# A change to a kernel

A Trainium2 kernel in raw Bass. Each change is traced through the code before it is run; then its result is given, and at the end why.

## The inputs

From the reference program:

~~~python
kernel_name = 'mk_adaln_attn_ffn_d1_seqx_r8_6bf23b'
~~~

The reference program's inputs, by name, type and shape:

~~~text
x: float32 [2, 512, 128]
cond_8: float32 [2, 8]
L0_cond_W_up: float32 [8, 256, 128]
L0_cond_b_up: float32 [8, 256]
L0_cond_W_gate: float32 [8, 256, 128]
L0_cond_b_gate: float32 [8, 256]
L0_cond_W_down: float32 [8, 128, 256]
L0_cond_b_down: float32 [8, 128]
L0_attn_Wq: float32 [128, 128]
L0_attn_bq: float32 [128]
L0_attn_Wk: float32 [128, 128]
L0_attn_bk: float32 [128]
L0_attn_Wv: float32 [128, 128]
L0_attn_bv: float32 [128]
L0_attn_Wo: float32 [128, 128]
L0_attn_bo: float32 [128]
L0_attn_conv_w: float32 [16, 16, 3]
L0_attn_conv_b: float32 [16]
L0_cond2_W_base: float32 [128, 128]
L0_cond2_b_base: float32 [128]
L0_cond2_As: float32 [8, 16, 128]
L0_cond2_Bs: float32 [8, 128, 16]
L0_ffn_wg: float32 [128, 8]
L0_ffn_w1: float32 [8, 128, 512]
L0_ffn_b1: float32 [8, 512]
L0_ffn_w2: float32 [8, 512, 128]
L0_ffn_b2: float32 [8, 128]
~~~

## The kernel

This version passes the check below.

~~~python
import numpy as np
import concourse.bass as bass
from concourse import mybir
from contextlib import ExitStack
B, S, C = 2, 512, 128
H, DH, TAPS = 16, 8, 3
E, HE, HID = 8, 256, 512
T = B * S
NT = T // 128
QT = S // 128
G = 4
NG = H // G
U = G * QT
RING = 8
AHEAD = 4
TURN = 6
STAGES = 10
AT_PE = {(0, 6): 0, (0, 8): 1, (0, 10): 2, (0, 12): 3, (0, 15): 6, (1, 2): 7, (NG - 1, 6): 4, (NG - 1, 9): 5}
AT_ACT = {(0, 7): 0, (0, 13): 3, (1, 3): 7, (NG - 1, 7): 4, (NG - 1, 10): 5}
AT_DVE = {(0, 9): 1, (0, 11): 2, (0, 13): 3, (1, 0): 6, (1, 1): 7, (1, 3): 8, (1, 5): 9, (NG - 1, 6): 10,
          (NG - 1, 8): 11, (NG - 1, 10): 5}
CAP = T // E
VW = 32
NJ = HID // 128
BQ, BK, BO, BB, CW = 0, 1, 2, 3, 4
CB = CW + H * TAPS
B1 = CB + H
WG = B1 + E * NJ
LW = WG + E
BV = LW + B
NCOLS = BV + C
WU, WGT, WD, EB = 0, HE, 2 * HE, 2 * HE + 2 * C
EW = EB + 5
ID, TRI, IO8, IP, IOTA = 0, 128, 256, 264, 272
NCONST = IOTA + E * CAP
def build(nc, cond, wexp, xT, wqkvo, lora, cols, b2row, w1, w2, consts, out):
    f32, f32r = mybir.dt.float32, mybir.dt.float32r
    u32 = mybir.dt.uint32
    ALU, ACT, AX = mybir.AluOpType, mybir.ActivationFunctionType, mybir.AxisListType
    with ExitStack() as ctx:
        def sb(name, shape, dt=f32):
            return ctx.enter_context(nc.sbuf_tensor(name, shape, dt))
        def sem(name):
            return ctx.enter_context(nc.semaphore(name))
        banks = [ctx.enter_context(nc.psum_tensor(n, [128, 512], f32))
                 for n in ("sc0", "sc1", "sc2", "sc3", "tp0", "tp1", "pvbank", "misc")]
        SC, TP, PV, MISC = banks[0:4], banks[4:6], banks[6], banks[7]
        FRONT = [banks[0:4], banks[4:8]]
        condS = sb("condS", [1, B * E])
        cmax = sb("cmax", [1, B * 8])
        cidx = sb("cidx", [1, B * 8], u32)
        we = sb("we", [128, B, EW])
        hb = sb("hb", [128, B, 2])
        xTs = sb("xTs", [128, T])
        wq = sb("wq", [128, 4, 128])
        lo_w = sb("lo_w", [128, 3, 128])
        bs = sb("bs", [128, B, 128])
        weff = sb("weff", [128, B, 128])
        col = sb("col", [128, NCOLS])
        b2s = sb("b2s", [128, E * C])
        w1s = sb("w1s", [128, E, HID])
        w2s = sb("w2s", [128, E, NJ, C])
        cst = sb("cst", [128, NCONST])
        ones = sb("ones", [128, 128])
        ones_r = sb("ones_r", [128, 128], f32r)
        tri_r = sb("tri_r", [128, 128], f32r)
        ident = cst[:, ID:ID + 128]
        RAW = sb("RAW", [128, S])
        yT = sb("yT", [128, B, S])
        Qh = sb("Qh", [128, B, S], f32r)
        Ql = sb("Ql", [128, B, S], f32r)
        Kp = sb("Kp", [128, B, S + 2])
        V = sb("V", [128, B, QT, H, DH])
        Vst = sb("Vst", [128, QT, G, VW])
        cwS = sb("cwS", [128, 2, TAPS])
        ta = sb("ta", [128, S])
        tc_ = sb("tc_", [128, S])
        td = sb("td", [128, 2, S])
        kc = sb("kc", [128, S])
        Pb = sb("Pb", [128, RING, S])
        kw, kv = Pb[:, RING - 1, :], Pb[:, RING - 2, :]
        Kh = sb("Kh", [128, 2, S], f32r)
        Kl = sb("Kl", [128, 2, S], f32r)
        spare = sb("spare", [128, 4])
        nbias = sb("nbias", [128, RING])
        PT = sb("PT", [128, G, QT, S])
        rec = sb("rec", [128, QT, 2, G // 2])
        O = sb("O", [128, QT, C])
        OT = sb("OT", [128, S])
        q32 = [RAW, OT]
        x1T, zT = yT[:, 0, :], yT[:, 1, :]
        X1 = sb("X1", [128, NT, C])
        Zh = sb("Zh", [128, NT, C], f32r)
        Zl = sb("Zl", [128, NT, C], f32r)
        lg = sb("lg", [128, QT, E])
        es = sb("es", [128, QT, E])
        eq = sb("eq", [128, QT, E])
        mask = sb("mask", [128, NT, E], f32r)
        r1 = sb("r1", [128, 7, QT])
        slot = sb("slot", [128, NT])
        gval = sb("gval", [128, NT])
        diag = sb("diag", [128, QT, 128], f32r)
        SR = sb("SR", [128, T])
        D = sb("D", [128, NT, T], f32r)
        EOh, EOl = Zh, Zl
        flat = PT[:, :, :, :].rearrange("p g k s -> p (g k s)")
        Ub = [[flat[:, (4 * b + i) * 512:(4 * b + i + 1) * 512] for i in range(2)] for b in range(B)]
        Tb = [[flat[:, (4 * b + 2 + i) * 512:(4 * b + 3 + i) * 512] for i in range(2)] for b in range(B)]
        Sb_ = [[flat[:, 4096 + (4 * b + i) * 512:4096 + (4 * b + i + 1) * 512] for i in range(2)] for b in range(B)]
        Hb = [[flat[:, 4096 + (4 * b + 2 + i) * 512:4096 + (4 * b + 3 + i) * 512] for i in range(2)] for b in range(B)]
        DT = flat[:, 0:1024]
        HT = [flat[:, 1024 + 512 * i:1536 + 512 * i].rearrange("p (j s) -> p j s", j=NJ) for i in range(2)]
        CT = flat[:, 2048:3072]
        OUT = flat[:, 3072:4096].rearrange("p (t m) -> p t m", t=NT)
        COMB = [[t[:, i, :] for t in (Qh, Ql, Kh, Kl) for i in range(2)],
                [D[:, e, 0:S] for e in range(E)]]
        EO = [ta, tc_]
        STAGE_BANK = [[MISC] * 8, [TP[0], SC[2], SC[3], TP[1], MISC, PV, SC[2], TP[0]]]
        names = """spare cond cmax cidx we0 we1 xt0 xt1 wq lora cols b2 w1 w2 cst outd
            hb bsc ones kpad vpad wefmm wefe
            mlp ut sm hm ymm yev qmm kmm vmm qev qhi qlo kev vev
            cw ac d kc hi lo sc mx ex tp evd eva vst pv raw
            otr rcp on o2t ote wo x1 xtr xte zmm zte ztr zhi zlo lgm nl nla esr nr msk cum rt
            slt dg srm sre disp0 dsp dtea dted onr k0 kl0 eo hmm heva hevd eom eoh eol dt2 cmb ctea cted ftr fo""".split()
        s = {n: sem("s_" + n) for n in names}
        block = ctx.enter_context(nc.Block())
        @block.sync
        def _(sp):
            sp.dma_start(condS[:, :], cond).then_inc(s["cond"], 16)
            sp.dma_start(xTs[:, 0:S], xT[:, 0:S]).then_inc(s["xt0"], 16)
            sp.wait_ge(s["cidx"], B)
            for b in range(B):
                e = sp.value_load(cidx[0:1, 8 * b:8 * b + 1], min_val=0, max_val=E - 1)
                sp.dma_start(we[:, b:b + 1, :], wexp[bass.ds(e, 1), :, :].rearrange("e p n -> p e n"))\
                    .then_inc(s[f"we{b}"], 16)
                if b == 0:
                    sp.dma_start(xTs[:, S:T], xT[:, S:T]).then_inc(s["xt1"], 16)
            sp.dma_start(cst[:, :], consts).then_inc(s["cst"], 16)
            sp.dma_start(w1s[:, :, :], w1).then_inc(s["w1"], 16)
            sp.dma_start(w2s[:, :, :, :], w2).then_inc(s["w2"], 16)
            sp.dma_start(b2s[:, :], b2row).then_inc(s["b2"], 16)
            rows = out.rearrange("(t p) c -> p t c", p=128)
            for t, end in ((0, 3), (3, 6), (6, NT)):
                sp.wait_ge(s["fo"], end)
                sp.dma_start(rows[:, t:end, :], OUT[:, t:end, :]).then_inc(s["outd"], 16)
            sp.wait_ge(s["outd"], 16 * 3)
        @block.gpsimd
        def _(pool):
            pool.memset(ones[:, :], 1.0).then_inc(s["ones"], 1)
            for b in range(B):
                pool.memset(Kp[:, b, 0:1], 0.0).then_inc(s["kpad"], 1)
                pool.memset(Kp[:, b, S + 1:S + 2], 0.0).then_inc(s["kpad"], 1)
            pool.memset(Vst[:, :, :, DH:DH + 1], 1.0).then_inc(s["vpad"], 1)
            pool.memset(Vst[:, :, :, DH + 1:VW], 0.0).then_inc(s["vpad"], 1)
            pool.wait_ge(s["cols"], 16)
            def fetch_taps(hd, o, n):
                src = col[:, CW + TAPS * o:CW + TAPS * (o + 1)] if isinstance(o, int) else \
                    col[:, bass.ds(CW + TAPS * o, TAPS)]
                if not isinstance(hd, int) or hd > 1:
                    pool.wait_ge(s["d"], hd - 1)
                pool.tensor_copy(cwS[:, n, :], src).then_inc(s["cw"], 1)
            def low_half(hd, n):
                pool.wait_ge(s["cw"], hd + 2)
                pool.wait_ge(s["hi"], hd + 1)
                pool.tensor_tensor(Kl[:, n, :], kc[:, :], Kh[:, n, :].bitcast(f32), ALU.subtract)\
                    .then_inc(s["lo"], 1)
            def outer_taps(hd, b, n):
                pool.tensor_scalar(ta[:, :], Kp[:, b, 0:S], cwS[:, n, 0:1], 1.0, ALU.mult, ALU.mult)\
                    .then_inc(s["ac"], 1)
                pool.tensor_scalar(tc_[:, :], Kp[:, b, 2:S + 2], cwS[:, n, 2:3], 1.0, ALU.mult, ALU.mult)\
                    .then_inc(s["ac"], 1)
                pool.wait_ge(s["ac"], 2 * hd)
                if not isinstance(hd, int) or hd >= 2:
                    pool.wait_ge(s["kc"], hd - 1)
                pool.tensor_tensor(td[:, n, :], ta[:, :], tc_[:, :], ALU.add).then_inc(s["d"], 1)
            pool.wait_ge(s["kpad"], 2 * B)
            fetch_taps(1, 1, 1)
            pool.wait_ge(s["cw"], 1)
            pool.wait_ge(s["kev"], 1)
            outer_taps(1, 0, 1)
            fetch_taps(2, 2, 0)
            pool.wait_ge(s["cw"], 2)
            outer_taps(2, 0, 0)
            fetch_taps(3, 3, 1)
            low_half(1, 1)
            outer_taps(3, 0, 1)
            pool.wait_ge(s["kev"], 2)
            def group(b, g):
                for j in range(G):
                    hd = H * b + G * g + j
                    o = G * g + j + 4
                    over = isinstance(g, int) and o >= H
                    if isinstance(g, int) and hd + 4 >= B * H:
                        if hd + 2 < B * H:
                            pool.wait_ge(s["hi"], hd + 3)
                            pool.tensor_tensor(Kl[:, j % 2, :], kc[:, :], Kh[:, j % 2, :].bitcast(f32),
                                               ALU.subtract).then_inc(s["lo"], 1)
                        continue
                    fetch_taps(hd + 4, o - H if over else o, j % 2)
                    low_half(hd + 2, j % 2)
                    outer_taps(hd + 4, b + 1 if over else b, j % 2)
            for b in range(B):
                with pool.Fori(0, NG - 1) as g:
                    group(b, g)
                group(b, NG - 1)
        @block.scalar
        def _(act):
            act.dma_start(col[:, :], cols).then_inc(s["cols"], 16)
            act.dma_start(lo_w[:, :, :], lora).then_inc(s["lora"], 16)
            act.dma_start(wq[:, :, :], wqkvo).then_inc(s["wq"], 16)
            act.wait_ge(s["spare"], 1)
            act.activation(spare[:, 2:3], spare[:, 0:1], ACT.Copy).then_inc(s["ex"], 1)
            act.activation(spare[:, 3:4], spare[:, 1:2], ACT.Copy).then_inc(s["eva"], 1)
            for b in range(B):
                act.wait_ge(s["hb"], b + 1)
                for i in range(2):
                    act.wait_ge(s["mlp"], 4 * b + i + 1)
                    act.activation(Ub[b][i], FRONT[b][i][:, :], ACT.Identity, bias=hb[:, b, i:i + 1], scale=0.5)\
                        .then_inc(s["ut"], 1)
                    act.activation(Tb[b][i], FRONT[b][i][:, :], ACT.Tanh, bias=hb[:, b, i:i + 1], scale=0.5)\
                        .then_inc(s["ut"], 1)
            def y(b):
                act.wait_ge(s["ymm"], b + 1)
                act.activation(yT[:, b, :], FRONT[b][0][:, :], ACT.Identity, bias=we[:, b, EB + 4:EB + 5])\
                    .then_inc(s["yev"], 1)
            def keys(b):
                act.wait_ge(s["kmm"], b + 1)
                act.activation(Kp[:, b, 1:S + 1], FRONT[b][1][:, :], ACT.Identity, bias=col[:, BK:BK + 1])\
                    .then_inc(s["kev"], 1)
            def high_queries(b):
                act.wait_ge(s["qev"], b + 1)
                act.activation(Qh[:, b, :], q32[b][:, :], ACT.Copy).then_inc(s["qhi"], 1)
            def high_first(hd):
                act.wait_ge(s["kc"], hd + 1)
                act.activation(Kh[:, hd, :], kc[:, :], ACT.Copy).then_inc(s["hi"], 1)
            y(0)
            y(1)
            keys(0)
            high_queries(0)
            high_first(0)
            keys(1)
            high_first(1)
            def high_half(hd, n):
                act.wait_ge(s["kc"], hd + 1)
                act.wait_ge(s["sc"], QT * (hd - 1))
                act.activation(Kh[:, n, :], kc[:, :], ACT.Copy).then_inc(s["hi"], 1)
            def exp(n, k):
                act.wait_ge(s["mx"], n + 2)
                act.activation(Pb[:, k, :], Pb[:, k, :], ACT.Exp, bias=nbias[:, k:k + 1], scale=-1.0)\
                    .then_inc(s["ex"], 1)
            def stage_values(b, g):
                act.wait_ge(s["pv"], 2 * (NG * b + g) + 1)
                src = V[:, b, :, bass.ds(G * g, G), :] if not isinstance(g, int) else \
                    V[:, b, :, G * g:G * g + G, :]
                act.activation(Vst[:, :, :, 0:DH], src, ACT.Copy).then_inc(s["vst"], 1)
            def after(b, k):
                tiles = slice(QT * b, QT * (b + 1))
                bank = STAGE_BANK[b][k]
                by_token = bank[:, :].rearrange("p (t m) -> p t m", t=QT)
                if k == 0:
                    act.wait_ge(s["o2t"], b + 1)
                    act.activation(OT[:, :], bank[:, :], ACT.Copy).then_inc(s["ote"], 1)
                elif k == 3:
                    act.wait_ge(s["nl"], b + 1)
                    act.activation(es[:, :, :], lg[:, :, :], ACT.Exp).then_inc(s["nla"], 1)
                elif k == 4:
                    act.wait_ge(s["xtr"], b + 1)
                    act.activation(X1[:, tiles, :], by_token, ACT.Copy).then_inc(s["xte"], 1)
                elif k == 5:
                    act.wait_ge(s["ztr"], b + 1)
                    act.activation(Zh[:, tiles, :], by_token, ACT.Copy).then_inc(s["zhi"], 1)
                elif k == 7:
                    act.wait_ge(s["srm"], b + 1)
                    act.activation(SR[:, S * b:S * (b + 1)], bank[:, :], ACT.Copy).then_inc(s["sre"], 1)
            def unit(b, g, u):
                n = U * (NG * b + g) + u
                hd = H * b + G * g + u // QT
                if b == 1 and isinstance(g, int) and (g, u) in AT_ACT:
                    after(0, AT_ACT[g, u])
                if u % 2 == 1:
                    act.wait_ge(s["tp"], n + 2)
                    act.activation(PT[:, u // QT % G, :, (u % QT) * 128:(u % QT + 1) * 128],
                                   TP[1][:, :].rearrange("p (k q) -> p k q", k=QT), ACT.Copy)\
                        .then_inc(s["eva"], 1)
                if not isinstance(g, int) or n + AHEAD < U * NG * B:
                    exp(n + AHEAD, (u + AHEAD) % RING)
                if u % QT == 0 and (not isinstance(g, int) or hd + 2 < B * H):
                    high_half(hd + 2, (u // QT) % 2)
                if u == 5:
                    stage_values(b, g)
            for k in range(AHEAD):
                exp(k, k)
            for u in range(TURN):
                if u == 1:
                    high_queries(1)
                elif u == 5:
                    act.wait_ge(s["vev"], B)
                    act.wait_ge(s["vpad"], 2)
                unit(0, 0, u)
            act.wait_ge(s["ones"], 1)
            act.wait_ge(s["cst"], 16)
            act.activation(ones_r[:, :], ones[:, :], ACT.Copy).then_inc(s["onr"], 1)
            act.activation(tri_r[:, :], cst[:, TRI:TRI + 128], ACT.Copy).then_inc(s["onr"], 1)
            with act.Fori(0, NG - 1) as g:
                for u in range(TURN, U + TURN):
                    unit(0, g + u // U, u % U)
            for u in range(TURN, U):
                unit(0, NG - 1, u)
            for u in range(U + TURN):
                unit(1, u // U, u % U)
            with act.Fori(1, NG - 1) as g:
                for u in range(TURN, U + TURN):
                    unit(1, g + u // U, u % U)
            for u in range(TURN, U):
                unit(1, NG - 1, u)
            for k in (0, 4, 3, 5):
                after(1, k)
            act.wait_ge(s["dsp"], 1)
            act.activation(DT[:, 0:512], SC[0][:, :], ACT.Copy).then_inc(s["dtea"], 1)
            def hidden(e):
                act.wait_ge(s["hmm"], e + 1)
                if e >= 2:
                    act.wait_ge(s["eom"], e - 1)
                for j in range(NJ):
                    act.activation(HT[0][:, j, :], SC[2][:, j * 128:(j + 1) * 128], ACT.Relu,
                                   bias=col[:, B1 + NJ * e + j:B1 + NJ * e + j + 1]).then_inc(s["heva"], 1)
            after(1, 7)
            hidden(0)
            for e in range(E):
                if e % 2 == 1 and e + 1 < E:
                    hidden(e + 1)
                act.wait_ge(s["eo"], e + 1)
                act.activation(EOh[:, e, :], EO[e % 2][:, 0:C], ACT.Copy).then_inc(s["eoh"], 1)
            act.wait_ge(s["cmb"], 1)
            act.activation(CT[:, 0:512], PV[:, :], ACT.Copy).then_inc(s["ctea"], 1)
        @block.vector
        def _(dve):
            dve.memset(nbias[:, 0:1], 0.0).then_inc(s["evd"], 1)
            dve.memset(nbias[:, 1:2], 0.0).then_inc(s["raw"], 1)
            dve.memset(nbias[:, 2:3], 0.0).then_inc(s["mx"], 1)
            dve.memset(nbias[:, 3:4], 0.0).then_inc(s["on"], 1)
            dve.memset(spare[:, 0:2], 0.0).then_inc(s["spare"], 1)
            dve.wait_ge(s["cond"], 16)
            for b in range(B):
                dve.max(cmax[:, 8 * b:8 * b + 8], condS[:, E * b:E * b + E]).then_inc(s["cmax"], 1)
            for b in range(B):
                dve.wait_ge(s["cmax"], b + 1)
                dve.max_index(cidx[:, 8 * b:8 * b + 8], cmax[:, 8 * b:8 * b + 8],
                              condS[:, E * b:E * b + E]).then_inc(s["cidx"], 1)
            dve.wait_ge(s["lora"], 16)
            dve.wait_ge(s["cols"], 16)
            for b in range(B):
                dve.tensor_scalar(bs[:, b, :], lo_w[:, 1, :], col[:, LW + b:LW + b + 1], 2.0,
                                  ALU.mult, ALU.mult).then_inc(s["bsc"], 1)
            for b in range(B):
                dve.wait_ge(s[f"we{b}"], 16)
                dve.tensor_scalar(hb[:, b, :], we[:, b, EB:EB + 2], 0.5, None, ALU.mult).then_inc(s["hb"], 1)
                dve.wait_ge(s["wefmm"], B)
                dve.tensor_tensor(weff[:, b, :], MISC[:, b * C:(b + 1) * C], lo_w[:, 2, :], ALU.add)\
                    .then_inc(s["wefe"], 1)
            def middle_tap(hd, b, o, n):
                at = CW + TAPS * o + 1
                w = col[:, at:at + 1] if isinstance(o, int) else col[:, bass.ds(at, 1)]
                dve.wait_ge(s["d"], hd)
                if isinstance(hd, int) and hd == 1:
                    dve.wait_ge(s["kl0"], 1)
                else:
                    dve.wait_ge(s["lo"], hd - 1)
                dve.scalar_tensor_tensor(kc[:, :], Kp[:, b, 1:S + 1], w, td[:, n, :], ALU.mult, ALU.add)\
                    .then_inc(s["kc"], 1)
            for b in range(B):
                for i in range(2):
                    dve.wait_ge(s["ut"], 4 * b + 2 * i + 2)
                    dve.scalar_tensor_tensor(Sb_[b][i], Tb[b][i], 1.0, Ub[b][i], ALU.add, ALU.mult)\
                        .then_inc(s["sm"], 1)
                for i in range(2):
                    dve.wait_ge(s["sm"], 2 * b + i + 1)
                    dve.wait_ge(s["mlp"], 4 * b + 3 + i)
                    dve.scalar_tensor_tensor(Hb[b][i], FRONT[b][2 + i][:, :], we[:, b, EB + 2 + i:EB + 3 + i],
                                             Sb_[b][i], ALU.add, ALU.mult).then_inc(s["hm"], 1)
            def queries(b):
                dve.wait_ge(s["qmm"], b + 1)
                dve.tensor_scalar(q32[b][:, :], FRONT[b][2][:, :], col[:, BQ:BQ + 1], -float(DH) ** -0.5,
                                  ALU.add, ALU.mult).then_inc(s["qev"], 1)
            def low_queries(b):
                dve.wait_ge(s["qhi"], b + 1)
                dve.tensor_tensor(Ql[:, b, :], q32[b][:, :], Qh[:, b, :].bitcast(f32), ALU.subtract)\
                    .then_inc(s["qlo"], 1)
            def values(b):
                dve.wait_ge(s["vmm"], b + 1)
                bv = col[:, BV:BV + C].rearrange("p (a c) -> p a c", a=1).broadcast_to([128, QT, C])
                dve.tensor_tensor(V[:, b, :, :, :].rearrange("p k h d -> p k (h d)"),
                                  FRONT[b][3][:, :].rearrange("p (k c) -> p k c", k=QT), bv, ALU.add)\
                    .then_inc(s["vev"], 1)
            def first_head():
                dve.wait_ge(s["kev"], 1)
                dve.wait_ge(s["kpad"], 2 * B)
                dve.tensor_scalar(kw[:, :], Kp[:, 0, 0:S], col[:, CW:CW + 1], None, ALU.mult).then_inc(s["k0"], 1)
                queries(0)
                dve.wait_ge(s["k0"], 1)
                dve.scalar_tensor_tensor(kv[:, :], Kp[:, 0, 2:S + 2], col[:, CW + 2:CW + 3], kw[:, :],
                                         ALU.mult, ALU.add).then_inc(s["k0"], 1)
                dve.wait_ge(s["k0"], 2)
                dve.scalar_tensor_tensor(kc[:, :], Kp[:, 0, 1:S + 1], col[:, CW + 1:CW + 2], kv[:, :],
                                         ALU.mult, ALU.add).then_inc(s["kc"], 1)
            first_head()
            low_queries(0)
            dve.wait_ge(s["hi"], 1)
            dve.tensor_tensor(Kl[:, 0, :], kc[:, :], Kh[:, 0, :].bitcast(f32), ALU.subtract).then_inc(s["kl0"], 1)
            middle_tap(1, 0, 1, 1)
            values(0)
            def maximum(n, k, o):
                cb = col[:, CB + o:CB + o + 1] if isinstance(o, int) else col[:, bass.ds(CB + o, 1)]
                dve.wait_ge(s["sc"], n + 1)
                dve.tensor_scalar(Pb[:, k, :], SC[k % 4][:, :], cb, None, ALU.subtract, ALU.min,
                                  accum_out=nbias[:, k:k + 1]).then_inc(s["mx"], 1)
            def raw_out(b, g):
                dve.wait_ge(s["pv"], 2 * (NG * b + g) + 1)
                dve.wait_ge(s["otr"], NG * b + g)
                dve.tensor_copy(RAW[:, :], PV[:, :]).then_inc(s["raw"], 1)
            def normalise(b, g):
                dve.wait_ge(s["otr"], NG * b + g + 1)
                t = MISC[:, :].rearrange("p (i t j w) -> p t i j w", i=2, t=QT, j=2)
                dve.reciprocal(rec[:, :, :, :], t[:, :, :, :, DH]).then_inc(s["rcp"], 1)
                dve.wait_ge(s["rcp"], NG * b + g)
                if isinstance(g, int):
                    at = (g - 1) % NG * G * DH
                    dst = O[:, :, at:at + G * DH]
                else:
                    dst = O[:, :, bass.ds(G * DH * (g - 1), G * DH)]
                for i in range(2):
                    r = rec[:, :, i, :].rearrange("p t (j a) -> p t j a", a=1).broadcast_to([128, QT, 2, DH])
                    o = dst.rearrange("p t (i j d) -> p t i j d", i=2, j=2)[:, :, i, :, :]
                    dve.tensor_tensor(o, t[:, :, i, :, 0:DH], r, ALU.mult).then_inc(s["on"], 1)
            def over_experts(a):
                return a.rearrange("p (t a) -> p t a", a=1).broadcast_to([128, QT, E])
            io8 = cst[:, IO8:IO8 + E].rearrange("p (a e) -> p a e", a=1).broadcast_to([128, QT, E])
            lmax, ssum, rs, gmax, idx, pos, s1 = (r1[:, i, :] for i in range(7))
            def after(b, k):
                tiles = slice(QT * b, QT * (b + 1))
                bank = STAGE_BANK[b][k % 8]
                n = [11 * b + (8 if k == 6 else 0)]
                def step(ins):
                    n[0] += 1
                    ins.then_inc(s["nr"], 1)
                    dve.wait_ge(s["nr"], n[0])
                if k == 1:
                    dve.wait_ge(s["wo"], b + 1)
                    dve.scalar_tensor_tensor(x1T, bank[:, :], col[:, BO:BO + 1], xTs[:, S * b:S * (b + 1)],
                                             ALU.add, ALU.add).then_inc(s["x1"], 1)
                elif k == 2:
                    dve.wait_ge(s["zmm"], b + 1)
                    dve.tensor_scalar(zT, bank[:, :], col[:, BB:BB + 1], None, ALU.add).then_inc(s["zte"], 1)
                elif k == 5:
                    dve.wait_ge(s["zhi"], b + 1)
                    dve.tensor_tensor(Zl[:, tiles, :], bank[:, :].rearrange("p (t m) -> p t m", t=QT),
                                      Zh[:, tiles, :].bitcast(f32), ALU.subtract).then_inc(s["zlo"], 1)
                elif k == 3:
                    L = bank[:, 0:QT * E].rearrange("p (t e) -> p t e", e=E)
                    dve.wait_ge(s["lgm"], b + 1)
                    step(dve.tensor_reduce(lmax, L, AX.X, ALU.max))
                    dve.tensor_tensor(lg[:, :, :], L, over_experts(lmax), ALU.subtract).then_inc(s["nl"], 1)
                    dve.wait_ge(s["nla"], b + 1)
                    step(dve.tensor_reduce(ssum, es[:, :, :], AX.X, ALU.add))
                    step(dve.reciprocal(rs, ssum))
                    step(dve.tensor_tensor(es[:, :, :], es[:, :, :], over_experts(rs), ALU.mult))
                    step(dve.tensor_reduce(gmax, es[:, :, :], AX.X, ALU.max))
                    step(dve.tensor_tensor(eq[:, :, :], es[:, :, :], over_experts(gmax), ALU.is_equal))
                    step(dve.scalar_tensor_tensor(eq[:, :, :], eq[:, :, :], -float(E), io8, ALU.mult, ALU.add))
                    step(dve.tensor_reduce(idx, eq[:, :, :], AX.X, ALU.min))
                    dve.scalar_tensor_tensor(mask[:, tiles, :], io8, -float(E), over_experts(idx),
                                             ALU.add, ALU.is_equal).then_inc(s["msk"], 1)
                elif k == 6:
                    dve.wait_ge(s["cum"], b + 1)
                    cum = bank[:, 64:64 + QT * E].rearrange("p (t e) -> p t e", e=E)
                    step(dve.tensor_tensor(eq[:, :, :], cum, mask[:, tiles, :].bitcast(f32), ALU.mult))
                    step(dve.tensor_reduce(pos, eq[:, :, :], AX.X, ALU.add))
                    step(dve.scalar_tensor_tensor(s1, idx, float(CAP), pos, ALU.mult, ALU.add))
                    dve.scalar_tensor_tensor(slot[:, tiles], pos, float(CAP), s1, ALU.is_le, ALU.mult)\
                        .then_inc(s["slt"], 1)
                    dve.scalar_tensor_tensor(gval[:, tiles], pos, float(CAP), gmax, ALU.is_le, ALU.mult)\
                        .then_inc(s["rt"], 1)
                elif k == 7:
                    dve.wait_ge(s["slt"], b + 1)
                    for q in range(QT):
                        dve.tensor_scalar(diag[:, q, :], ident, slot[:, QT * b + q:QT * b + q + 1], None, ALU.mult)\
                            .then_inc(s["dg"], 1)
                elif k in (8, 9, 10, 11):
                    t = QT * b + k - 8
                    dve.wait_ge(s["slt"], b + 1)
                    dve.tensor_scalar(D[:, t, :], cst[:, IOTA:IOTA + T], slot[:, t:t + 1], None, ALU.is_equal)\
                        .then_inc(s["disp0"], 1)
            def unit(b, g, u):
                n = U * (NG * b + g) + u
                m, j = u + AHEAD, u // QT
                if not (isinstance(g, int) and b + g == 0):
                    if u == 4:
                        raw_out(b, g)
                    elif u == 5:
                        normalise(b, g)
                if b == 1 and isinstance(g, int) and (g, u) in AT_DVE:
                    after(0, AT_DVE[g, u])
                if not isinstance(g, int) or n + AHEAD < U * NG * B:
                    over = isinstance(g, int) and G * g + m // QT >= H
                    maximum(n + AHEAD, m % RING, G * g + m // QT - (H if over else 0))
                if u % 2 == 0:
                    dve.wait_ge(s["tp"], n + 2)
                    dve.tensor_copy(PT[:, j % G, :, (u % QT) * 128:(u % QT + 1) * 128],
                                    TP[0][:, :].rearrange("p (k q) -> p k q", k=QT))\
                        .then_inc(s["evd"], 1)
                if u % QT == 2 and (not isinstance(g, int) or H * b + G * g + j + 3 < B * H):
                    over = isinstance(g, int) and G * g + j + 3 >= H
                    middle_tap(H * b + G * g + j + 3, b + 1 if over else b,
                               G * g + j + 3 - (H if over else 0), (j + 1) % 2)
            for k in range(AHEAD):
                maximum(k, k, 0)
            middle_tap(2, 0, 2, 0)
            for u in range(TURN):
                if u == 0:
                    queries(1)
                elif u == 2:
                    low_queries(1)
                    values(1)
                unit(0, 0, u)
            with dve.Fori(0, NG - 1) as g:
                for u in range(TURN, U + TURN):
                    unit(0, g + u // U, u % U)
            for u in range(TURN, U):
                unit(0, NG - 1, u)
            dve.wait_ge(s["cst"], 16)
            for u in range(U + TURN):
                unit(1, u // U, u % U)
            with dve.Fori(1, NG - 1) as g:
                for u in range(TURN, U + TURN):
                    unit(1, g + u // U, u % U)
            for u in range(TURN, U):
                unit(1, NG - 1, u)
            def spread(e, b):
                dve.tensor_scalar(COMB[b][e], SR[:, S * b:S * (b + 1)], cst[:, IP + e:IP + e + 1],
                                  None, ALU.is_equal).then_inc(s["dt2"], 1)
            raw_out(1, NG)
            dve.wait_ge(s["sre"], 1)
            spread(0, 0)
            spread(1, 0)
            normalise(1, NG)
            spread(2, 0)
            spread(3, 0)
            after(1, 1)
            spread(4, 0)
            spread(5, 0)
            after(1, 2)
            spread(6, 0)
            spread(7, 0)
            for k in (3, 5, 6, 8, 9, 10, 11, 7):
                after(1, k)
            dve.wait_ge(s["dsp"], 2)
            dve.tensor_copy(DT[:, 512:1024], SC[1][:, :]).then_inc(s["dted"], 1)
            dve.wait_ge(s["b2"], 16)
            for e in range(E):
                if e % 2 == 0:
                    dve.wait_ge(s["hmm"], e + 2)
                    if e >= 2:
                        dve.wait_ge(s["eom"], e)
                    for j in range(NJ):
                        at = B1 + NJ * (e + 1) + j
                        dve.tensor_scalar(HT[1][:, j, :], SC[3][:, j * 128:(j + 1) * 128],
                                          col[:, at:at + 1], 0.0, ALU.add, ALU.max).then_inc(s["hevd"], 1)
                if e == 0:
                    dve.wait_ge(s["sre"], 2)
                spread(e, 1)
                dve.wait_ge(s["eom"], e + 1)
                if e >= 2:
                    dve.wait_ge(s["eoh"], e - 1)
                    dve.wait_ge(s["eol"], e - 1)
                dve.tensor_tensor(EO[e % 2][:, 0:C], TP[e % 2][:, 0:C], b2s[:, e * C:(e + 1) * C], ALU.add)\
                    .then_inc(s["eo"], 1)
                dve.wait_ge(s["eoh"], e + 1)
                dve.tensor_tensor(EOl[:, e, :], EO[e % 2][:, 0:C], EOh[:, e, :].bitcast(f32), ALU.subtract)\
                    .then_inc(s["eol"], 1)
            dve.wait_ge(s["cmb"], 2)
            dve.tensor_copy(CT[:, 512:1024], MISC[:, :]).then_inc(s["cted"], 1)
            for t in range(NT):
                dve.wait_ge(s["ftr"], t // QT + 1)
                bank = SC[t // QT]
                dve.scalar_tensor_tensor(OUT[:, t, :], bank[:, (t % QT) * 128:(t % QT + 1) * 128],
                                         gval[:, t:t + 1], X1[:, t, :], ALU.mult, ALU.add).then_inc(s["fo"], 1)
        @block.tensor
        def _(pe):
            pe.wait_ge(s["ones"], 1)
            for _ in range(10):
                pe.matmul(SC[0][:, 0:128], ones[:, :], ones[:, :], start=True, stop=True)
            pe.wait_ge(s["lora"], 16)
            for b in range(B):
                pe.wait_ge(s["bsc"], b + 1)
                pe.matmul(MISC[:, b * C:(b + 1) * C], lo_w[:, 0, :], bs[:, b, :], start=True, stop=True).then_inc(s["wefmm"], 1)
            for b in range(B):
                pe.wait_ge(s[f"xt{b}"], 16)
                pe.wait_ge(s[f"we{b}"], 16)
                for i in range(4):
                    if b and i == 3:
                        pe.wait_ge(s["wefe"], B)
                    pe.matmul(FRONT[b][i][:, :], we[:, b, i * 128:(i + 1) * 128], xTs[:, S * b:S * (b + 1)],
                              start=True, stop=True).then_inc(s["mlp"], 1)
            pe.wait_ge(s["wq"], 16)
            def gated(b):
                pe.wait_ge(s["ut"], 4 * b + 2)
                for i in range(2):
                    pe.wait_ge(s["hm"], 2 * b + i + 1)
                    mm = pe.matmul(FRONT[b][0][:, :], we[:, b, WD + i * C:WD + (i + 1) * C], Hb[b][i],
                                   start=(i == 0), stop=(i == 1))
                mm.then_inc(s["ymm"], 1)
            def project(b):
                bank = FRONT[b]
                pe.wait_ge(s["yev"], b + 1)
                pe.matmul(bank[1][:, :], wq[:, 1, :], yT[:, b, :], start=True, stop=True).then_inc(s["kmm"], 1)
                pe.matmul(bank[2][:, :], wq[:, 0, :], yT[:, b, :], start=True, stop=True).then_inc(s["qmm"], 1)
                for k in range(QT):
                    mm = pe.matmul(bank[3][:, k * 128:(k + 1) * 128], yT[:, b, k * 128:(k + 1) * 128], wq[:, 2, :],
                                   start=True, stop=True)
                mm.then_inc(s["vmm"], 1)
            gated(0)
            gated(1)
            project(0)
            project(1)
            def scores(n, hd, b, u):
                k, q = u % 4, u % QT
                qh, ql = Qh[:, b, q * 128:(q + 1) * 128], Ql[:, b, q * 128:(q + 1) * 128]
                h2 = (u // QT) % 2
                if q == 0:
                    pe.wait_ge(s["hi"], hd + 1)
                    pe.wait_ge(s["lo"], hd)
                pe.wait_ge(s["mx"], n - 2)
                pe.matmul(SC[k][:, :], ql, Kh[:, h2, :], start=True, stop=False)
                pe.matmul(SC[k][:, :], qh, Kl[:, h2, :], start=False, stop=False)
                pe.matmul(SC[k][:, :], qh, Kh[:, h2, :], start=False, stop=True).then_inc(s["sc"], 1)
            def outputs(hd, j, gi, tiles):
                pe.wait_ge(s["evd"], 2 * hd + 5)
                pe.wait_ge(s["eva"], 2 * hd + 5)
                if j == 0:
                    pe.wait_ge(s["vst"], gi + 1)
                    pe.wait_ge(s["raw"], gi + 1)
                for k in tiles:
                    for f in range(2):
                        for i in range(2):
                            at = 32 * (2 * f + i)
                            x = PT[:, j + i, k, :].rearrange("p (l f c) -> p l f c", l=2, f=2)[:, :, f, :]
                            mm = pe.matmul(PV[at:at + VW, 128 * j:128 * (j + 2)], Vst[:, k, j + i, :], x,
                                           start=(k == 0), stop=(k == QT - 1))
                if k == QT - 1:
                    mm.then_inc(s["pv"], 1)
            def turn(bank, src, name):
                for q in range(QT):
                    mm = pe.transpose(bank[:, q * 128:(q + 1) * 128], src(q), ident)
                mm.then_inc(s[name], 1)
            def by_token(b, g):
                pe.wait_ge(s["on"], 2 * (NG * b + g) - 1)
                if b and not isinstance(g, int):
                    pe.wait_ge(s["sre"], 1)
                elif b and g:
                    pe.wait_ge(s["zlo" if g == NG else "sre"], 1)
                pe.wait_ge(s["raw"], NG * b + g + 1)
                turn(MISC, lambda j: RAW[:, j * 128:(j + 1) * 128], "otr")
            def after(b, k):
                bank = STAGE_BANK[b][k]
                if k == 0:
                    pe.wait_ge(s["on"], 2 * NG * (b + 1) + 1)
                    turn(bank, lambda q: O[:, q, :], "o2t")
                elif k == 1:
                    pe.wait_ge(s["ote"], b + 1)
                    pe.matmul(bank[:, :], wq[:, 3, :], OT[:, :], start=True, stop=True).then_inc(s["wo"], 1)
                elif k == 2:
                    pe.wait_ge(s["x1"], b + 1)
                    pe.matmul(bank[:, :], weff[:, b, :], x1T, start=True, stop=True).then_inc(s["zmm"], 1)
                elif k == 3:
                    pe.wait_ge(s["zte"], b + 1)
                    for q in range(QT):
                        mm = pe.matmul(bank[:, q * E:(q + 1) * E], zT[:, q * 128:(q + 1) * 128],
                                       col[:, WG:WG + E], start=True, stop=True)
                    mm.then_inc(s["lgm"], 1)
                elif k == 4:
                    if b == 0:
                        pe.wait_ge(s["on"], 2 * (2 * NG - 1) + 1)
                    turn(bank, lambda q: x1T[:, q * 128:(q + 1) * 128], "xtr")
                elif k == 5:
                    if b == 0:
                        pe.wait_ge(s["xte"], 1)
                    turn(bank, lambda q: zT[:, q * 128:(q + 1) * 128], "ztr")
                elif k == 6:
                    pe.wait_ge(s["msk"], b + 1)
                    pe.wait_ge(s["onr"], 2)
                    at = bank[:, 64:64 + QT * E].rearrange("p (t e) -> p t e", e=E)
                    mm = pe.matmul(at, tri_r[:, :], mask[:, QT * b:QT * (b + 1), :], start=True, stop=False)
                    for p in range(QT * (b + 1) - 1):
                        first = max(p + 1 - QT * b, 0)
                        mm = pe.matmul(at[:, first:, :], ones_r[:, :],
                                       mask[:, p:p + 1, :].broadcast_to([128, QT - first, E]),
                                       start=False, stop=(p == QT * (b + 1) - 2))
                    mm.then_inc(s["cum"], 1)
                elif k == 7:
                    pe.wait_ge(s["dg"], QT * (b + 1))
                    pe.matmul(bank[:, :], ones_r[:, :], diag[:, :, :], start=True, stop=True).then_inc(s["srm"], 1)
            def unit(b, g, u):
                gi = NG * b + g
                n, m = U * gi + u, u + AHEAD
                if not isinstance(g, int) or n + AHEAD < U * NG * B:
                    over = isinstance(g, int) and G * g + m // QT >= H
                    scores(n + AHEAD, H * b + G * g + m // QT, b + 1 if over else b, m)
                pe.wait_ge(s["ex"], n + 2)
                pe.wait_ge(s["evd" if u % 2 == 0 else "eva"], (U // 2) * gi + u // 2 + 1)
                for k in range(QT):
                    mm = pe.transpose(TP[u % 2][:, k * 128:(k + 1) * 128],
                                      Pb[:, u % RING, k * 128:(k + 1) * 128], ident)
                mm.then_inc(s["tp"], 1)
                if u % (2 * QT) in (1, 3) and not (isinstance(g, int) and b + g == 0 and u < QT):
                    outputs(H * b + G * g + u // QT - 2, (u // QT - 2) % G, gi - (1 if u < QT else 0),
                            (0, 1) if u % QT == 1 else (2, 3))
                if u == 4 and not (isinstance(g, int) and b + g == 0):
                    by_token(b, g)
                if b == 1 and isinstance(g, int) and (g, u) in AT_PE:
                    after(0, AT_PE[g, u])
            pe.wait_ge(s["qhi"], 1)
            pe.wait_ge(s["qlo"], 1)
            pe.wait_ge(s["hi"], 1)
            pe.wait_ge(s["kl0"], 1)
            for k in range(AHEAD):
                if k == AHEAD - 1:
                    pe.wait_ge(s["vev"], 1)
                qh, ql = Qh[:, 0, k * 128:(k + 1) * 128], Ql[:, 0, k * 128:(k + 1) * 128]
                pe.matmul(SC[k][:, :], ql, Kh[:, 0, :], start=True, stop=False)
                pe.matmul(SC[k][:, :], qh, Kl[:, 0, :], start=False, stop=False)
                pe.matmul(SC[k][:, :], qh, Kh[:, 0, :], start=False, stop=True).then_inc(s["sc"], 1)
            pe.wait_ge(s["cst"], 16)
            pe.transpose(TP[0][:, 0:128], ones[:, :], ident).then_inc(s["tp"], 1)
            pe.transpose(TP[0][:, 128:256], ones[:, :], ident).then_inc(s["pv"], 1)
            pe.transpose(TP[0][:, 256:384], ones[:, :], ident).then_inc(s["otr"], 1)
            pe.wait_ge(s["kev"], B)
            for u in range(TURN):
                unit(0, 0, u)
            pe.wait_ge(s["qhi"], B)
            pe.wait_ge(s["qlo"], B)
            pe.wait_ge(s["vev"], B)
            with pe.Fori(0, NG - 1) as g:
                for u in range(TURN, U + TURN):
                    unit(0, g + u // U, u % U)
            for u in range(TURN, U):
                unit(0, NG - 1, u)
            for u in range(U + TURN):
                unit(1, u // U, u % U)
            with pe.Fori(1, NG - 1) as g:
                for u in range(TURN, U + TURN):
                    unit(1, g + u // U, u % U)
            for u in range(TURN, U):
                unit(1, NG - 1, u)
            def dispatch(t, h):
                pe.wait_ge(s["disp0"], t + 1)
                pe.matmul(SC[h][:, :], Zl[:, t, :], D[:, t, 512 * h:512 * (h + 1)], start=(t == 0), stop=False)
                mm = pe.matmul(SC[h][:, :], Zh[:, t, :], D[:, t, 512 * h:512 * (h + 1)],
                               start=False, stop=(t == NT - 1))
                if t == NT - 1:
                    mm.then_inc(s["dsp"], 1)
            pe.wait_ge(s["mx"], U * NG * B + 1)
            dispatch(0, 0)
            dispatch(0, 1)
            outputs(B * H - 2, G - 2, B * NG - 1, range(QT))
            by_token(1, NG)
            dispatch(1, 0)
            dispatch(1, 1)
            for k in (0, 1, 2, 4, 3, 5):
                after(1, k)
            dispatch(2, 0)
            dispatch(2, 1)
            after(1, 6)
            dispatch(3, 0)
            dispatch(3, 1)
            for t in range(QT, NT):
                for h in range(2):
                    dispatch(t, h)
            after(1, 7)
            def up(e):
                pe.wait_ge(s["dtea" if e < E // 2 else "dted"], 1)
                if e >= 2:
                    pe.wait_ge(s[("heva", "hevd")[e % 2]], NJ * (e // 2))
                for j in range(NJ):
                    mm = pe.matmul(SC[2 + e % 2][:, j * 128:(j + 1) * 128], w1s[:, e, j * 128:(j + 1) * 128],
                                   DT[:, e * CAP:(e + 1) * CAP], start=True, stop=True)
                mm.then_inc(s["hmm"], 1)
            def down(e):
                if e >= 2:
                    pe.wait_ge(s["eol"], e - 1)
                bank = TP[e % 2][:, 0:C]
                for j in range(NJ):
                    pe.wait_ge(s[("heva", "hevd")[e % 2]], NJ * (e // 2) + j + 1)
                    mm = pe.matmul(bank, HT[e % 2][:, j, :], w2s[:, e, j, :], start=(j == 0), stop=(j == NJ - 1))
                mm.then_inc(s["eom"], 1)
            def combine(e):
                pe.wait_ge(s["eol"], e + 1)
                pe.wait_ge(s["dt2"], E + e + 1)
                for b, bank in enumerate((PV, MISC)):
                    m = COMB[b][e]
                    pe.matmul(bank[:, :], EOl[:, e, :], m, start=(e == 0), stop=False)
                    mm = pe.matmul(bank[:, :], EOh[:, e, :], m, start=False, stop=(e == E - 1))
                    if e == E - 1:
                        mm.then_inc(s["cmb"], 1)
            pe.wait_ge(s["w1"], 16)
            pe.wait_ge(s["w2"], 16)
            up(0)
            up(1)
            pe.wait_ge(s["sre"], B)
            for e in range(E):
                down(e)
                if e + 2 < E:
                    up(e + 2)
                if e:
                    combine(e - 1)
            combine(E - 1)
            for h in range(2):
                pe.wait_ge(s[("ctea", "cted")[h]], 1)
                for q in range(QT):
                    t = QT * h + q
                    mm = pe.transpose(SC[h][:, q * 128:(q + 1) * 128], CT[:, t * 128:(t + 1) * 128], ident)
                mm.then_inc(s["ftr"], 1)
def kernel(**a):
    import concourse.bacc as bacc
    from concourse.bass_utils import run_bass_kernel_spmd
    a = {k: np.asarray(v) for k, v in a.items()}
    f = np.float32
    p = "L0_cond_"
    parts = [a[p + "W_up"].transpose(0, 2, 1), a[p + "W_gate"].transpose(0, 2, 1),
             a[p + "W_down"].transpose(0, 2, 1).reshape(E, 2, 128, C).transpose(0, 2, 1, 3).reshape(E, 128, 2 * C),
             a[p + "b_up"].reshape(E, 2, 128).transpose(0, 2, 1),
             a[p + "b_gate"].reshape(E, 2, 128).transpose(0, 2, 1),
             a[p + "b_down"].reshape(E, C, 1)]
    q = "L0_attn_"
    cols = [a[q + "bq"].reshape(C, 1), a[q + "bk"].reshape(C, 1), a[q + "bo"].reshape(C, 1),
            a["L0_cond2_b_base"].reshape(C, 1),
            np.repeat(a[q + "conv_w"].transpose(1, 0, 2), DH, axis=0).reshape(C, H * TAPS),
            np.repeat(a[q + "conv_b"].reshape(1, H), 128, axis=0),
            a["L0_ffn_b1"].reshape(E * NJ, 128).T, a["L0_ffn_wg"],
            np.repeat(a["cond_8"], 16, axis=1).T, np.repeat(a[q + "bv"].reshape(1, C), 128, axis=0)]
    lane = np.arange(128)
    consts = np.concatenate([
        np.eye(128), lane[:, None] <= lane[None, :],
        np.repeat((np.arange(E) + E)[None], 128, axis=0),
        1 + lane[:, None] + CAP * np.arange(E)[None],
        np.repeat(1 + np.arange(E * CAP)[None], 128, axis=0)], axis=1).astype(f)
    arrays = {
        "cond": a["cond_8"].reshape(1, B * E),
        "wexp": np.concatenate(parts, axis=2),
        "xT": a["x"].reshape(T, C).T,
        "wqkvo": np.stack([a[q + n].T for n in ("Wq", "Wk", "Wv", "Wo")], axis=1),
        "lora": np.stack([a["L0_cond2_As"].reshape(128, C),
                          a["L0_cond2_Bs"].transpose(0, 2, 1).reshape(128, C), a["L0_cond2_W_base"].T], axis=1),
        "cols": np.concatenate(cols, axis=1),
        "b2row": np.repeat(a["L0_ffn_b2"].reshape(1, E * C), 128, axis=0),
        "w1": a["L0_ffn_w1"].transpose(1, 0, 2),
        "w2": a["L0_ffn_w2"].reshape(E, NJ, 128, C).transpose(2, 0, 1, 3),
        "consts": consts,
    }
    arrays = {"in_" + k: np.ascontiguousarray(v) for k, v in arrays.items()}
    nc = bacc.Bacc("TRN2", target_bir_lowering=False, num_devices=1)
    args = [nc.dram_tensor(k, v.shape, mybir.dt.from_np(v.dtype), kind="ExternalInput").ap()
            for k, v in arrays.items()]
    out = nc.dram_tensor("out", (T, C), mybir.dt.float32, kind="ExternalOutput").ap()
    build(nc, *args, out)
    r = run_bass_kernel_spmd(nc, [arrays], core_ids=[0])
    return r.results[0]["out"].reshape(B, S, C)
~~~

## The check

Each version is built for the chip and then run in the instruction-level simulator with its race detector on. The run must end, and the outputs must be finite and agree with the reference within bounds. A version can fail by a data race, a semaphore race, a deadlock, NaN or inf, wrong values, a read of memory that it has not written, or a refusal by the build. The simulator fills memory that was never written with NaN and refuses most reads of bytes that still belong to an earlier tile.

## Change 1, to the kernel above

~~~diff
--- before.py
+++ after.py
@@ -121,7 +121,7 @@
             mlp ut sm hm ymm yev qmm kmm vmm qev qhi qlo kev vev
             cw ac d kc hi lo sc mx ex tp evd eva vst pv raw
             otr rcp on o2t ote wo x1 xtr xte zmm zte ztr zhi zlo lgm nl nla esr nr msk cum rt
-            slt dg srm sre disp0 dsp dtea dted onr k0 kl0 eo hmm heva hevd eom eoh eol dt2 cmb ctea cted ftr fo""".split()
+            slt gm dg srm sre disp0 dsp dtea dted onr k0 kl0 eo hmm heva hevd eom eoh eol dt2 cmb ctea cted ftr fo""".split()
         s = {n: sem("s_" + n) for n in names}
         block = ctx.enter_context(nc.Block())
         @block.sync
@@ -291,7 +291,7 @@
             for k in range(AHEAD):
                 exp(k, k)
             for u in range(TURN):
-                if u == 1:
+                if u == 2:
                     high_queries(1)
                 elif u == 5:
                     act.wait_ge(s["vev"], B)
@@ -439,7 +439,7 @@
             def after(b, k):
                 tiles = slice(QT * b, QT * (b + 1))
                 bank = STAGE_BANK[b][k % 8]
-                n = [11 * b + (8 if k == 6 else 0)]
+                n = [9 * b + (6 if k == 6 else 0)]
                 def step(ins):
                     n[0] += 1
                     ins.then_inc(s["nr"], 1)
@@ -461,10 +461,13 @@
                     step(dve.tensor_reduce(lmax, L, AX.X, ALU.max))
                     dve.tensor_tensor(lg[:, :, :], L, over_experts(lmax), ALU.subtract).then_inc(s["nl"], 1)
                     dve.wait_ge(s["nla"], b + 1)
+                    dve.tensor_reduce(gmax, es[:, :, :], AX.X, ALU.max).then_inc(s["gm"], 1)
                     step(dve.tensor_reduce(ssum, es[:, :, :], AX.X, ALU.add))
                     step(dve.reciprocal(rs, ssum))
-                    step(dve.tensor_tensor(es[:, :, :], es[:, :, :], over_experts(rs), ALU.mult))
-                    step(dve.tensor_reduce(gmax, es[:, :, :], AX.X, ALU.max))
+                    dve.tensor_tensor(es[:, :, :], es[:, :, :], over_experts(rs), ALU.mult).then_inc(s["gm"], 1)
+                    dve.wait_ge(s["gm"], 3 * b + 1)
+                    dve.tensor_tensor(gmax, gmax, rs, ALU.mult).then_inc(s["gm"], 1)
+                    dve.wait_ge(s["gm"], 3 * b + 3)
                     step(dve.tensor_tensor(eq[:, :, :], es[:, :, :], over_experts(gmax), ALU.is_equal))
                     step(dve.scalar_tensor_tensor(eq[:, :, :], eq[:, :, :], -float(E), io8, ALU.mult, ALU.add))
                     step(dve.tensor_reduce(idx, eq[:, :, :], AX.X, ALU.min))
@@ -516,10 +519,11 @@
                 maximum(k, k, 0)
             middle_tap(2, 0, 2, 0)
             for u in range(TURN):
-                if u == 0:
+                if u == 1:
                     queries(1)
-                elif u == 2:
+                elif u == 3:
                     low_queries(1)
+                elif u == 5:
                     values(1)
                 unit(0, 0, u)
             with dve.Fori(0, NG - 1) as g:
@@ -538,7 +542,11 @@
             def spread(e, b):
                 dve.tensor_scalar(COMB[b][e], SR[:, S * b:S * (b + 1)], cst[:, IP + e:IP + e + 1],
                                   None, ALU.is_equal).then_inc(s["dt2"], 1)
-            raw_out(1, NG)
+            dve.wait_ge(s["pv"], 4 * NG + 1)
+            dve.wait_ge(s["otr"], B * NG)
+            dve.tensor_copy(RAW[:, 0:384], PV[:, 0:384]).then_inc(s["raw"], 1)
+            dve.wait_ge(s["pv"], 4 * NG + 2)
+            dve.tensor_copy(RAW[:, 384:512], PV[:, 384:512]).then_inc(s["raw"], 1)
             dve.wait_ge(s["sre"], 1)
             spread(0, 0)
             spread(1, 0)
@@ -648,6 +656,16 @@
                                            start=(k == 0), stop=(k == QT - 1))
                 if k == QT - 1:
                     mm.then_inc(s["pv"], 1)
+            def last_outputs(l):
+                pe.wait_ge(s["evd"], B * H * QT // 2 + l)
+                pe.wait_ge(s["eva"], B * H * QT // 2 + l)
+                for k in range(QT):
+                    for f in range(2):
+                        for i in range(2):
+                            at, q = 32 * (2 * f + i), 2 * l + f
+                            mm = pe.matmul(PV[at:at + VW, 256 + 128 * l:384 + 128 * l], Vst[:, k, 2 + i, :],
+                                           PT[:, 2 + i, k, q * 128:(q + 1) * 128], start=(k == 0), stop=(k == QT - 1))
+                mm.then_inc(s["pv"], 1)
             def turn(bank, src, name):
                 for q in range(QT):
                     mm = pe.transpose(bank[:, q * 128:(q + 1) * 128], src(q), ident)
@@ -657,7 +675,7 @@
                 if b and not isinstance(g, int):
                     pe.wait_ge(s["sre"], 1)
                 elif b and g:
-                    pe.wait_ge(s["zlo" if g == NG else "sre"], 1)
+                    pe.wait_ge(s["sre"], 1)
                 pe.wait_ge(s["raw"], NG * b + g + 1)
                 turn(MISC, lambda j: RAW[:, j * 128:(j + 1) * 128], "otr")
             def after(b, k):
@@ -750,6 +768,8 @@
                 for u in range(TURN, U + TURN):
                     unit(1, g + u // U, u % U)
             for u in range(TURN, U):
+                if u == U - 1:
+                    last_outputs(0)
                 unit(1, NG - 1, u)
             def dispatch(t, h):
                 pe.wait_ge(s["disp0"], t + 1)
@@ -761,8 +781,13 @@
             pe.wait_ge(s["mx"], U * NG * B + 1)
             dispatch(0, 0)
             dispatch(0, 1)
-            outputs(B * H - 2, G - 2, B * NG - 1, range(QT))
-            by_token(1, NG)
+            last_outputs(1)
+            pe.wait_ge(s["on"], 2 * B * NG - 1)
+            pe.wait_ge(s["zlo"], 1)
+            for i in range(QT):
+                pe.wait_ge(s["raw"], B * NG + (1 if i < QT - 1 else 2))
+                mm = pe.transpose(MISC[:, i * 128:(i + 1) * 128], RAW[:, i * 128:(i + 1) * 128], ident)
+            mm.then_inc(s["otr"], 1)
             dispatch(1, 0)
             dispatch(1, 1)
             for k in (0, 1, 2, 4, 3, 5):
~~~

### Trace

1. Hunks in order.
 - Names: semaphore `gm` is added.
 - ACT first turn: `high_queries(1)` moves from u=1 to u=2.
 - DVE `after`: the `nr` base becomes 9·b (+6).
 - DVE k=3: `gmax` is reduced from unscaled `es`, then multiplied by `rs`. It touches `es`, `gmax`, `rs`, `gm`.
 - DVE first turn: `queries(1)` moves to u=1, `low_queries(1)` to u=3, `values(1)` to u=5. These touch banks PV and MISC, `OT`, `Ql`, `V`.
 - DVE tail: `raw_out(1, NG)` becomes two copies, PV columns 0:384 and 384:512, one `raw` each.
 - PE: new `last_outputs(l)` writes PV columns 256+128l : 384+128l.
 - PE `by_token`: the `zlo` alternative is dropped.
 - PE: `last_outputs(0)` goes before unit 15 of the last group. `last_outputs(1)` and four transposes into MISC replace `outputs` and `by_token(1, NG)`.

2. Does the moved first-turn work deadlock? ACT at u=2 waits `qev` >= 2, given by DVE before its unit 1. DVE gets there after unit 0, which needs `sc` >= 5 and `tp` >= 2. PE supplies both, since `hi` >= 2 is set before the turn and PE unit 0 needs only `ex` >= 2. DVE at u=3 waits `qhi` >= 2. ACT posts it after its unit 1, which needs `tp` >= 3 from PE unit 1. ACT at u=5 waits `vev` >= 2. DVE posts it at u=5, after unit 4 with `tp` >= 6. PE unit 4 needs `ex` >= 6 (`exp(4)`, ACT unit 0), plus `hi` >= 3 and `lo` >= 2 for `scores(8)`. `high_half(2, 0)` in ACT unit 0 feeds those. No cycle appears.

3. Can PE overwrite PV or MISC before the later reads? FRONT[1][2] is PV and FRONT[1][3] is MISC. PE first writes PV at u=9 and MISC at u=4 of group 1, both after `pe.wait_ge(s["qhi"], B)`, `qlo` and `vev` >= B. `OT` has no other user that early. The waits after the turn close this.

4. `nr` counts. Counted k=3 steps are lmax, ssum, rs, eq, eq, idx = 6. k=6 has 3. That makes 9 per batch, so b=1 starts at 9 and its k=6 at 15, matching `9 * b + (6 if k == 6 else 0)`.

5. `gm` counts. Each batch posts gmax reduce (3b+1), es scaling (3b+2), gmax product (3b+3). The wait for 3b+1 precedes the product. The wait for 3b+3 precedes `is_equal`. All three increments come from the one DVE FIFO, so neither wait can be met by a foreign increment. `rs` was completed by its `step` wait. Scaling `es` in place follows the gmax read, with the `nr` waits on the later ssum and rs instructions in between. The first reduce follows `nla`, so `es` is written.

6. Does the value change? Multiplying by a positive `rs` with rounding is monotone, so max(es)·rs has the same bits as max(es·rs). `is_equal` still finds its element, and ties resolve as before. Operands are SBUF fp32 [128, 4], legal on this engine.

7. Geometry of `last_outputs`. The old call used heads 2 and 3, columns 256:512, with x = tiles q = 2l+f at column 256+128l and partition 32(2f+i). The new code gives `at, q = 32 * (2 * f + i), 2 * l + f` and the same column. They match. Each (f, i) has its own quadrant and k runs 0..3 with start at k=0. For l=1, start clears written bits of finished groups only, so the data survives.

8. Are the PT tiles ready? l=0 needs units 8, 9, 12, 13. Global unit 124 gives `evd` = 64 and 125 gives `eva` = 64; the wait is 16·4/2+0 = 64. l=1 needs units 14 and 15, giving 65 and 65, and the wait is 65. `vst` and `raw` for this group were awaited in `outputs` at u=9. Columns 0:256 finish at u=11.

9. `pv` values. It starts at 1, and seven full groups give 15. The j=0 output of group 7 gives 16, `last_outputs(0)` 17, `last_outputs(1)` 18. DVE waits 17 (4·NG+1), copies 0:384, waits 18, copies 384:512. `raw` stands at 8 before, then 9 and 10; PE waits 9 for i<3 and 10 for i=3. `otr` is 8 before and 9 after, which `normalise(1, NG)` needs. The counts agree, and no byte is copied before it is written.

10. Can DVE read bank PV while PE writes it? The first copy `dve.tensor_copy(RAW[:, 0:384], PV[:, 0:384])` may start once `pv` is 17. PE's `last_outputs(1)` then writes PV columns 384:512 in all four quadrants. PE's waits between the two calls are:
 - unit 15: `ex` >= 129 and `eva` >= 64, both from ACT;
 - `mx` >= 129, posted by DVE at unit 11;
 - `disp0` >= 1, posted early;
 - `evd` >= 65, posted by DVE unit 14, before the copy;
 - `eva` >= 65, ACT unit 15.
None follows the copy. The copy's first `raw` increment (9) is waited on only later, in the transpose loop. In the other direction DVE waits for 17, not 18. The copy and these matmuls are therefore unordered.

11. Does column disjointness save it? The Trainium skill's PSUM page states that a TensorE write and a VectorE read in one bank × 32-partition quadrant collide even at disjoint columns. Reads may return wrong data, and guarding must be by bank and quadrant. The copy covers 128 partitions and the matmuls cover quadrants 0 to 3 of that same bank. The surrounding code keeps this discipline: `wefe` waits `wefmm` >= B before reading either half of MISC, and `outputs` waits on `raw` at j=0. The replaced `raw_out(1, NG)` waited for 17 when that meant the last write by `outputs`. So the exposure is new.

12. Could timing hide it? The copy may begin right after DVE unit 14, while PE still has unit 15, ACT's evacuation and two dispatches to go. It may well finish first, but that is duration and not an order.

13. MISC at the end: PE waits `on` >= 15 and `zlo` >= 1 before the transposes, and `sre` was awaited for group 2 on. `by_token(1, 4)` is no longer called, so dropping its `zlo` branch loses nothing. RAW's old reader is closed by `otr` >= 8.

14. Weighing. Counts, geometry, arithmetic and the first-turn moves all hold. The one fault is the unordered pair on bank PV: the DVE copy of 0:384 against `last_outputs(1)`. An order-based detector that works by bank would report it on every schedule. One that works only by bytes, or by actual overlap, could let it through. The forecast is a data race by PSUM bank conflict.

Verdict before the run: it fails with a data race (chance of passing: 33 in 100).

### Result

The version failed with a data race.

~~~text
PsumBankConflict: PSUM bank conflict (core 0): PE WRITE(pvbank) and the earlier DVE READ(pvbank) both use PSUM bank 6, partitions 0-31, and nothing orders them: the earlier instruction is DVE instruction #312 and engine PE is only synchronized with DVE instructions through #311.
Prior Instruction I-1739 : DVE TensorCopy wait:S[s_otr]>=8 out=[dt.float32@RAW_set:[[512, 128], [1, 384]]] in=[dt.float32@pvbank_set:[[512, 128], [1, 384]]]  update:S[s_raw]++1
Current Instruction I-3290 :  PE Matmult wait:S[s_eva]>=65 out=[dt.float32@pvbank_set+384:[[512, 32], [1, 128]]] in=[dt.float32@PT_set+4352:[[8192, 128], [1, 128]], dt.float32@Vst_set+64:[[512, 128], [1, 32]]] start_tensor_calc=True stop_tensor_calc=False tile_size=(128, 32) tile_position=(0, 0) 
~~~

## Trying a fix

Step 10 found this fault: the PE write at `pvbank_set+384` that waits `s_eva` >= 65 is `last_outputs(1)`, and DVE #312 is the copy of columns 0:384. PE must wait for that copy's `raw` increment, 9; delaying the copy to `pv` 18 would undo the split.

~~~diff
--- before.py
+++ after.py
@@ -782,4 +782,5 @@
             dispatch(0, 0)
             dispatch(0, 1)
+            pe.wait_ge(s["raw"], B * NG + 1)
             last_outputs(1)
             pe.wait_ge(s["on"], 2 * B * NG - 1)
~~~

`raw` stands at 8 before the tail, so 9 means the first copy is complete before PE writes bank 6 again. That copy needs `pv` 17 and `otr` 8, both posted earlier by PE, so no cycle forms. The second copy's increment to 10 follows `pv` 18 and hence the new wait. Batch 1's `gm` chain and the split transposes into MISC have not run yet; their counts hold, so a hidden second fault is the small remaining risk. Chance of passing: 92 in 100.

The patched version passed the check.

The patched version passed and the check reported no second fault, though it was not run on a chip. The wait cures the fault: the read of columns 0:384 is finished before `last_outputs(1)` writes bank 6. It gives up the overlap of that copy with these matmuls, which the same quadrants of one bank do not allow, and keeps the two copies. No hunk was tested alone.

## Why change 1 failed

The deciding rule is the Trainium skill's PSUM page: a TensorE write and a VectorE read in one bank × quadrant collide even at disjoint columns. Before the change `raw_out(1, NG)` waited for `pv` 17, then the last write by `outputs` into the bank, and `by_token(1, NG)` made PE wait for the copy's `raw` increment, 9, before PE wrote that bank again, so no matmul into that bank could run beside the copy. For accesses that overlap in time on a chip, the page reports mostly wrong reads and an error status.

The trace in hindsight. The forecast was right. Step 10 decided it, by listing PE's waits and finding none behind the copy; step 11 supplied the bank rule. Step 8 is false in "16·4/2+0 = 64": that product is 32, while the code's `B * H * QT // 2` is 2·16·4/2 = 64. Step 8 also says "l=1 needs units 14 and 15"; tiles q=2,3 of heads 2 and 3 need units 10, 11, 14 and 15, though the wait covers them all. Step 13's "awaited for group 2 on" is late by one if groups count from 0: `elif b and g` waits from g=1. The result settles step 14's doubt: the checker works by bank and by order. Step 2 is too narrow in "PE unit 0 needs only `ex` >= 2": its `scores(4)` also waits for `lo` >= 1 and `mx` >= 2, and its transposes wait for `evd` >= 1, though none of these depends on the moved work. The patched version keeps every hunk and adds one wait, which supports the conclusions of steps 2 to 9.

To carry over. When one PSUM evacuation is split so that a VectorE read of early columns can run before TensorE's last write, look for a wait between them by bank and quadrant; disjoint columns do not help.
